# A change to a kernel

A Trainium2 kernel in raw Bass. Each change is traced through the code before it is run; then its result is given, and at the end why.

## The inputs

From the reference program:

~~~python
kernel_name = 'mk_seq_preln_d1_jaxref_r4_17151c'
_drawn_inputs = setup_inputs
def setup_inputs(seed: int=0):
    np.random.seed(seed)
    _w = jnp.asarray
    def _L0_attn_setup():
        import jax, jax.numpy as jnp
        import numpy as np
        DIM_MODEL = 512
        DQK = 64
        DV = 64
        NUM_HEADS = 32
        NUM_GROUPS = 8
        H_PER_G = NUM_HEADS // NUM_GROUPS
        ROPE_THETA = 10000.0
        RMS_EPS = 1e-06
        def _rope(x):
            d = x.shape[-1]
            s = x.shape[-2]
            inv_freq = 1.0 / ROPE_THETA ** (jnp.arange(0, d, 2, dtype=jnp.float32) / d)
            ang = jnp.arange(s, dtype=jnp.float32)[:, None] * inv_freq[None, :]
            cos, sin = (jnp.cos(ang), jnp.sin(ang))
            x1, x2 = (x[..., :d // 2], x[..., d // 2:])
            return jnp.concatenate([x1 * cos - x2 * sin, x2 * cos + x1 * sin], axis=-1)
        key = jax.random.key(seed)
        k1, k2, k3 = jax.random.split(key, 3)
        b, s = (2, 512)
        concat = NUM_HEADS * DQK + NUM_GROUPS * (DQK + DV)
        x = jax.random.normal(k1, (b, s, DIM_MODEL), dtype=jnp.float32)
        w_in = jax.random.normal(k2, (concat, DIM_MODEL), dtype=jnp.float32) * DIM_MODEL ** (-0.5)
        w_out = jax.random.normal(k3, (DIM_MODEL, NUM_HEADS * DV), dtype=jnp.float32) * (NUM_HEADS * DV) ** (-0.5)
        rms_w = jnp.ones((DIM_MODEL,), dtype=jnp.float32)
        return {'x': x, 'w_in': w_in, 'w_out': w_out, 'rms_w': rms_w}
    _L0_attn_in = _L0_attn_setup()
    def _L0_ffn_setup():
        import jax, jax.numpy as jnp
        import numpy as np
        D_MODEL = 512
        D_EXPERT = 2048
        EPS = 1e-08
        def ternary_quant(w):
            scale = jnp.mean(jnp.abs(w)) + EPS
            q = jnp.clip(jnp.round(w / scale), -1.0, 1.0) * scale
            return w + jax.lax.stop_gradient(q - w)
        key = jax.random.key(seed)
        k_x, k_up, k_gate, k_down = jax.random.split(key, 4)
        std_in = 1.0 / np.sqrt(D_MODEL)
        std_exp = 1.0 / np.sqrt(D_EXPERT)
        return {'x': jax.random.normal(k_x, (4, 512, D_MODEL), dtype=jnp.float32), 'W_up': jax.random.normal(k_up, (D_EXPERT, D_MODEL), dtype=jnp.float32) * std_in, 'W_gate': jax.random.normal(k_gate, (D_EXPERT, D_MODEL), dtype=jnp.float32) * std_in, 'W_down': jax.random.normal(k_down, (D_MODEL, D_EXPERT), dtype=jnp.float32) * std_exp}
    _L0_ffn_in = _L0_ffn_setup()
    _d = {'L0_attn_x': _L0_attn_in['x'], 'L0_attn_w_in': _L0_attn_in['w_in'], 'L0_attn_w_out': _L0_attn_in['w_out'], 'L0_attn_rms_w': _L0_attn_in['rms_w'], 'L0_ffn_W_up': _L0_ffn_in['W_up'], 'L0_ffn_W_gate': _L0_ffn_in['W_gate'], 'L0_ffn_W_down': _L0_ffn_in['W_down']}
    _x0 = _d['L0_attn_x']
    _d['L0_attn_x'] = jax.random.normal(jax.random.fold_in(jax.random.key(seed), 1), (1, 2048, 512), dtype=_x0.dtype)
    del _x0
    return _d
def setup_inputs(seed=0):
    import zlib
    import numpy as np
    out = dict(_drawn_inputs(seed))
    spreads = {'L0_attn_rms_w': (1.0, 0.6)}
    factors = {}
    for name, (base, spread) in spreads.items():
        noise = np.random.default_rng([zlib.crc32(name.encode()), seed]).standard_normal(out[name].shape)
        drawn = base * np.exp(spread * noise) if base else spread * noise
        out[name] = jnp.asarray(drawn.astype(out[name].dtype))
    for name, factor in factors.items():
        out[name] = (out[name] * factor).astype(out[name].dtype)
    return out
~~~

## The kernel

This version passes the check below. Parts that the changes do not touch are left out, as marked.

~~~python
import math
from contextlib import ExitStack
import numpy as np
import concourse.bass as bass
from concourse import mybir
F32 = mybir.dt.float32
F16 = mybir.dt.float16
BF16 = mybir.dt.bfloat16
ALU = mybir.AluOpType
ACT = mybir.ActivationFunctionType
AX = mybir.AxisListType
P = 128
S = 2048
D = 512
KT = D // P
TT = S // P
DH = 64
GROUPS = 8
HG = 4
ROPED = (HG + 1) * DH
GC = ROPED + DH
C = HG * GROUPS * DH
CT = C // P
CHUNK = 512
TPC = CHUNK // P
NCH = S // CHUNK
E = 2048
ET = E // P
# ... lines 29 to 41 left out
def normalise(nc, x, rms_w, resid_dram, yh, yl, ident, ahead):
    x_v = x[0].rearrange("(n p) d -> p n d", p=P)
    r_v = resid_dram.rearrange("(n p) d -> p n d", p=P)
    with ExitStack() as ctx:
# ... lines 46 to 60 left out
        pt = ctx.enter_context(nc.psum_tensor("n_pt", [P, TPC, KT, P], F32))
# ... lines 62 to 182 left out
        def _(pe):
            pe.wait_ge(ident_in, 16)
            for n in range(TT):
# ... lines 186 to 188 left out
                for k in range(KT):
                    last = nc.tensor.transpose(pt[:, n % TPC, k, :], y[:, n % TPC, k * P:(k + 1) * P], ident[:, :])
                last.then_inc(yt_ready, 1)
UNITS = NCH * HG
KEY_TILES = [TPC * (u // HG + 1) for u in range(UNITS)]
FIRST_STEP = [sum(KEY_TILES[:u]) for u in range(UNITS + 1)]
STEPS = FIRST_STEP[UNITS]
PIECES = STEPS
# ... lines 197 to 206 left out
HI_LAG = 5
QK_LOW_LAG = 6
TILES_KEPT = 4
HEAD = 3
POOL_STEPS = [i for i in range(STEPS) if i % 8 in (1, 3, 4, 6, 7)]
DVE_STEPS = [i for i in range(STEPS) if i not in POOL_STEPS]
DVE_HEAD, POOL_HEAD = (sum(i < HEAD for i in steps) for steps in (DVE_STEPS, POOL_STEPS))
def step_of(i):
    u = max(w for w in range(UNITS) if FIRST_STEP[w] <= i)
    return u, i - FIRST_STEP[u]
def first_query_tile(c, j):
    return max(0, j - TPC * c)
def score_bank(i):
    return i % SBANKS if i < STEPS - 1 else 1
def bank_before(i):
    return next(p for p in range(i - 1, i - 1 - 2 * SBANKS, -1) if score_bank(p % STEPS) == score_bank(i))
EXP_AHEAD = -min(bank_before(i) for i in range(SBANKS + 1))
def opening():
    idle = [(None, None, [])] * QK_LOW_LAG
    out = [(None, ("proj", 0, t), []) for t in range(TPC)] + idle
    out += [(None, ("proj", 0, TPC + i), [(0, 0, i)]) for i in range(KEY_TILES[0])]
    out += [(None, None, [(0, 1, i)]) for i in range(KEY_TILES[1])]
    return out
def slots():
    jobs = {}
    def place(slots, ahead, c):
        for t in range(TPC):
            jobs[slots[t * len(slots) // TPC]] = ("proj", ahead, TPC * c + t)
    first = FIRST_STEP
    place(range(first[2], first[5] - 2), 0, 2)
    place(range(first[6] + 4, first[9] - 1), 0, 3)
    place(range(first[10] + 2, first[13]), 1, 0)
    place(range(first[14], first[15] + 4), 1, 1)
    out = []
    for u in range(UNITS):
        n = KEY_TILES[u]
        ahead, w = divmod(u + 2, UNITS)
        m = KEY_TILES[w]
        for j in range(n):
            pieces = [(ahead, w, i) for i in range(m) if i * n // m == j]
# ... lines 247 to 262 stand in the diff
    last_proj = {}
    for n, (_, job, _) in enumerate(SLOTS):
        if job:
            last_proj[job[1], job[2] // TPC] = n
    timed = []
    for c in range(NCH):
        done = (FIRST_STEP[HG * (c + 1)] + LOW_OUT_LAG + 6) % STEPS
        behind = -int(c == NCH - 1)
        timed += [(done, ("turn", c, 0, behind)), (done + 4, ("store", c, 0, behind))]
    for (ahead, c), n in last_proj.items():
        for h in range(HG):
            before = UNITS * ahead + HG * (c - 2) + h
            free = FIRST_STEP[before + 1] + 1
            wanted = UNITS * ahead + HG * c + h - 2
            wanted = STEPS * (wanted // UNITS) + FIRST_STEP[wanted % UNITS]
            timed.append((max(n + QK_LOW_LAG + 2, free, wanted - 6), ("hh", c, h, ahead)))
        timed.append((n + QK_LOW_LAG + 4, ("k", c, 0, ahead)))
    for n, (_, _, pieces) in enumerate(SLOTS):
        for ahead, u, i in pieces:
            if i == KEY_TILES[u] - 1:
                timed.append((n + 2.5, ("lm", *divmod(u, HG), ahead)))
    wrapped = [(n - STEPS, (*item[:3], item[3] - 1)) if n >= STEPS else (n, item) for n, item in timed]
    return [item for _, item in sorted(wrapped, key=lambda e: e[0])]
TRANSFERS = transfers()
def slot(part, n):
    return part[n] if 0 <= n < len(part) else (None, None, [])
def attention(nc, w_in_t, w_out_t, attn_dram, yh, yl, ident, consts, cos, sin, wraw, raw):
    w_v = w_in_t.rearrange("g (k p) n -> p g k n", p=P)
    out_v = attn_dram.rearrange("x (c t) p (g a) q -> x g c p t (a q)", t=TPC, g=GROUPS)
    with ExitStack() as ctx:
        sb = lambda name, shape, dt: ctx.enter_context(nc.sbuf_tensor(name, shape, dt))
        sem = lambda name: ctx.enter_context(nc.semaphore(name))
        ident16, big, mask_kq, mask_qk = (consts[:, i, :] for i in range(4))
        wh = sb("wh", [P, KT, GC], F16)
        wl = sb("wl", [P, KT, GC], F16)
        rope_a = sb("rope_a", [P, TILES_KEPT, HG + 1, DH], F32)
        rope_b = sb("rope_b", [P, TILES_KEPT, HG + 1, DH], F32)
        qk_hi = sb("qk_hi", [P, 2, HG + 1, TPC, 2, DH], F16)
        qk_lo = sb("qk_lo", [P, 2, HG + 1, TPC, 2, DH], F16)
        k_hl = sb("k_hl", [P, 2, S], F16)
# ... lines 303 to 323 left out
        w_loaded = sem("w_loaded")
        w_high = sem("w_high")
        w_low = sem("w_low")
# ... lines 327 to 333 left out
        hh_in = [[sem(f"hh_in{b}{h}") for h in range(HG)] for b in range(2)]
        lm_in = [[sem(f"lm_in{b}{h}") for h in range(HG)] for b in range(2)]
        k_in = [sem(f"k_in{c}") for c in range(NCH)]
# ... lines 337 to 352 left out
        def wait_low(eng, g, i):
            if i in POOL_STEPS:
                eng.wait_ge(low_pool, g * len(POOL_STEPS) + POOL_STEPS.index(i) + 1)
            else:
                eng.wait_ge(low_dve, g * len(DVE_STEPS) + DVE_STEPS.index(i) + 1)
# ... lines 358 to 365 left out
        def _(sp):
            load_w = lambda g: sp.dma_start(wraw[:, :, :], w_v[:, g])\
                .then_inc(w_loaded, 16)
# ... lines 369 to 371 left out
            def query_high(g, c, h, ahead):
                gg = g + ahead
                sp.wait_ge(qk_high, gg * TT + TPC * (c + 1))
                if (before := UNITS * ahead + HG * (c - 2) + h) >= 0:
                    sp.wait_ge(exp_done, g * STEPS + FIRST_STEP[before + 1] + EXP_AHEAD)
                sp.dma_start_transpose(q_hh[:, c % 2, h, :].rearrange("p (t q) -> p t q", t=TPC),
                                       qk_hi[:, c % 2, h].rearrange("p t a d -> p (t a d)")).then_inc(hh_in[c % 2][h], 16)
            def query_low(g, c, h, ahead):
                gg = g + ahead
                sp.wait_ge(qk_low, gg * TT + TPC * (c + 1) + TILES_KEPT)
                sp.wait_ge(m_ready, gg * UNITS + HG * c + h + 1)
                if (before := UNITS * ahead + HG * (c - 2) + h) >= 0:
                    sp.wait_ge(exp_done, g * STEPS + FIRST_STEP[before + 1] + EXP_AHEAD)
                sp.dma_start_transpose(q_lm[:, c % 2, h, :].rearrange("p (t q) -> p t q", t=TPC),
                                       qk_lo[:, c % 2, h].rearrange("p t a d -> p (t a d)")).then_inc(lm_in[c % 2][h], 16)
            def keys(g, c, _, ahead):
                gg, side = g + ahead, (g + ahead) % 2
                sp.wait_ge(qk_high, gg * TT + TPC * (c + 1))
                sp.wait_ge(qk_low, gg * TT + TPC * (c + 1) + TILES_KEPT)
                for to, source in ((k_h1, qk_hi), (k_hl, qk_lo)):
                    sp.dma_start_transpose(to[:, side, c * CHUNK:(c + 1) * CHUNK].rearrange("p (t q) -> p t q", t=TPC),
                                           source[:, c % 2, HG].rearrange("p t a d -> p (t a d)")).then_inc(k_in[c], 16)
            def turn_out(g, c, _, behind):
                gg = g + behind
                if gg < 0:
                    return
                use = gg * NCH // 2 + c // 2
                sp.wait_ge(o_norm, gg * UNITS + HG * (c + 1) + 2)
                sp.wait_ge(o_stored[c % 2], 32 * use + 32)
                for x in range(2):
                    sp.dma_start_transpose(o_turn[:, c % 2, x].rearrange("p t (a q) -> p (t a) q", q=P),
                                           o_hl[:, c % 2, x].rearrange("p t h d -> p (t h d)")).then_inc(o_turned[c % 2], 16)
            def store(g, c, _, behind):
                gg = g + behind
                if gg < 0:
                    return
                use = gg * NCH // 2 + c // 2
                sp.wait_ge(o_turned[c % 2], 32 * use + 64)
                for x in range(2):
                    sp.dma_start(out_v[x, gg, c], o_turn[:, c % 2, x]).then_inc(o_stored[c % 2], 16)
            query_high(0, 0, 0, 0)
            keys(0, 0, 0, 0)
            query_high(0, 0, 1, 0)
            query_low(0, 0, 0, 0)
            for h in range(2, HG):
                query_high(0, 0, h, 0)
            query_low(0, 0, 1, 0)
            keys(0, 1, 0, 0)
            for h in range(HG):
# ... lines 421 to 443 stand in the diff
            def group(g, par, part):
                def side_read(kind, ahead, *arg):
                    if kind == "piece":
                        pe.wait_ge(maxs_used, (g + ahead) * PIECES + FIRST_STEP[arg[0]] + arg[1] + 1)
                    else:
                        pe.wait_ge(v_low, (g + ahead) * TT + arg[0] + 1)
                def take_bank(*item):
# ... lines 451 to 457 stand in the diff
                    if t == 0:
                        pe.wait_ge(w_low, (g + ahead + 1) * KT)
                    bank = take_bank("proj", ahead, t)
                    tok = slice(t * P, (t + 1) * P)
                    passes = [(yh, wh), (yh, wl), (yl, wh)]
                    for kt in range(KT):
                        for n, (a, b) in enumerate(passes):
                            last = nc.tensor.matmul(bank[:, 0:GC], a[:, kt, tok], b[:, kt, :],
                                                    start=(kt == 0 and n == 0), stop=(kt == KT - 1 and n == 2))
                    last.then_inc(misc_ready, 1)
                def max_piece(ahead, u, i):
                    c, h = divmod(u, HG)
                    t, kk = divmod(i, c + 1)
                    if i == 0:
                        pe.wait_ge(hh_in[c % 2][h], 16 * (2 * (g + ahead) + c // 2 + 1))
                        if h == 0:
                            pe.wait_ge(k_in[c], 32 * (g + ahead + 1))
                    bank = take_bank("piece", ahead, u, i)
                    width = CHUNK if kk < c else (t + 1) * P
                    last = nc.tensor.matmul(bank[:, 0:width], q_hh[:, c % 2, h, t * P:(t + 1) * P],
                                            k_hl[:, par ^ ahead, kk * CHUNK:kk * CHUNK + width], start=True, stop=(kk < c))
                    if kk == c:
                        last = nc.tensor.matmul(bank[:, width - P:width], big, mask_qk, start=False, stop=True)
                    last.then_inc(maxs_ready, 1)
                def scores(i, ahead=0):
                    gg, side = g + ahead, par ^ ahead
                    u, j = step_of(i)
                    c, h = divmod(u, HG)
                    if j == 0:
                        pe.wait_ge(lm_in[c % 2][h], 16 * (2 * gg + c // 2 + 1))
                    pe.wait_ge(exp_done, gg * STEPS + bank_before(i) + 1 + EXP_AHEAD)
                    r = first_query_tile(c, j)
                    diag = j >= TPC * c
                    keys = slice(j * P, (j + 1) * P)
                    out = sbank(i)[:, r * P:CHUNK]
                    nc.tensor.matmul(out, k_hl[:, side, keys], q_hh[:, c % 2, h, r * P:CHUNK], start=True, stop=False)
                    last = nc.tensor.matmul(out, k_h1[:, side, keys], q_lm[:, c % 2, h, r * P:CHUNK],
                                            start=False, stop=not diag)
                    if diag:
                        last = nc.tensor.matmul(sbank(i)[:, r * P:(r + 1) * P], big, mask_kq, start=False, stop=True)
                    last.then_inc(scores_ready, 1)
                def values(i):
                    u, j = step_of(i)
                    c = u // HG
                    if j == 0:
                        pe.wait_ge(o_out, g * UNITS + u + 1)
                    pe.wait_ge(exp_done, g * STEPS + i + 1 + EXP_AHEAD)
                    wait_low(pe, g, i)
                    for t in range(first_query_tile(c, j), TPC):
                        o = obank[:, t * VU:(t + 1) * VU]
                        weights = p_high[:, i % RING, t * P:(t + 1) * P]
                        nc.tensor.matmul(o, weights, v[:, par, j, 0:VU], start=(j == 0 and t == 0), stop=False,
                                         skip_group_check=True)
                        nc.tensor.matmul(o[:, 0:DH], weights, v[:, par, j, VL:VW], start=False, stop=False,
                                         skip_group_check=True)
                        last = nc.tensor.matmul(o, pl[:, i % RING, t * P:(t + 1) * P], v[:, par, j, 0:VU],
                                                start=False, stop=(j == TPC * c + t), skip_group_check=True)
                    last.then_inc(pv_done, 1)
                for step, job, pieces in part:
                    if step is not None and step >= HEAD:
                        scores(step)
                    for piece in pieces[:1]:
                        max_piece(*piece)
                    used = step - PV_LAG if step is not None else -1
                    starts_unit = used in FIRST_STEP
                    if used >= 0 and not starts_unit:
                        values(used)
                    if job:
                        project(*job[1:])
                    for piece in pieces[1:]:
# ... lines 528 to 545 stand in the diff
            def group(g, par, part):
                jobs_before = 0 if part is OPENING else len(OPENING_JOBS) + g * len(JOBS)
                def weights_high(ahead, kt):
                    if kt == 0:
                        act.wait_ge(w_loaded, (g + ahead + 1) * 16)
                    nc.scalar.activation(wh[:, kt, :], wraw[:, kt, :], ACT.Copy, scale=W_SCALE).then_inc(w_high, 1)
                def exps(i, ahead=0):
                    gg = g + ahead
                    u, j = step_of(i)
                    r = first_query_tile(u // HG, j)
                    act.wait_ge(scores_ready, gg * STEPS + i + 1)
                    if i >= RING or ahead:
                        act.wait_ge(pv_done, gg * STEPS + i - RING + 1)
                    nc.scalar.activation(p32[:, i % RING, r * P:CHUNK], sbank(i)[:, r * P:CHUNK], ACT.Exp,
                                         scale=SCALE).then_inc(exp_done, 1)
                def job_out(k, kind, ahead, *arg):
                    act.wait_ge(misc_ready, jobs_before + k + 1)
                    side = par ^ ahead
                    bank = side_bank(part, (kind, ahead, *arg))
                    t, = arg
                    nc.scalar.activation(v[:, side, t, 0:DH], bank[:, ROPED:GC], ACT.Copy,
                                         scale=1.0 / W_SCALE).then_inc(v_high, 1)
                def qk_high_part(ahead, t):
                    (c, tt), gg = divmod(t, TPC), g + ahead
                    act.wait_ge(roped_ready, gg * TT + t + 1)
                    if tt == 0 and (ahead or c >= 2):
                        for h in range(HG):
                            act.wait_ge(hh_in[c % 2][h], 16 * (2 * gg + c // 2))
                        act.wait_ge(k_in[(c - 2) % NCH], 32 * (gg + (c >= 2)))
                    turned = rope_a[:, t % TILES_KEPT]
                    nc.scalar.activation(qk_hi[:, c % 2, 0:HG, tt], turned[:, 0:HG].unsqueeze(2).broadcast_to([P, HG, 2, DH]),
                                         ACT.Copy)
                    nc.scalar.activation(qk_hi[:, c % 2, HG, tt, 0, :], turned[:, HG], ACT.Copy)
                    nc.scalar.activation(qk_lo[:, c % 2, HG, tt, 1, :], turned[:, HG], ACT.Copy).then_inc(qk_high, 1)
                def unit_high(u):
                    act.wait_ge(o_scaled, g * UNITS + u + 2)
                    wait_turned(act, g, u)
                    nc.scalar.activation(unit_part(0, u), onorm[:, u % 2], ACT.Copy).then_inc(o_high, 1)
                def unit_out(u):
                    act.wait_ge(pv_done, g * STEPS + FIRST_STEP[u + 1])
                    act.wait_ge(o_norm, g * UNITS + u + 1)
                    nc.scalar.activation(osb[:, u % 2].rearrange("p t w -> p (t w)"), obank, ACT.Copy).then_inc(o_out, 1)
                if part is OPENING:
                    for kt in range(KT):
                        weights_high(0, kt)
                k = 0
                for n in range(len(part) + 1):
                    step = slot(part, n)[0]
                    if job := slot(part, n - 1)[1]:
                        job_out(k, *job)
                        k += 1
                    if job := slot(part, n - HI_LAG)[1]:
                        qk_high_part(*job[1:])
# ... lines 599 to 620 stand in the diff
            nc.vector.memset(v[:, :, :, DH:DH + 1], 1.0).then_inc(ones_set, 1)
            for n, (s, ahead) in enumerate(((qk_low, TILES_KEPT), (exp_done, EXP_AHEAD),
                                             (o_out, 1), (o_norm, 1), (o_turned[0], 32), (o_turned[1], 32),
                                             (o_stored[0], 32), (o_stored[1], 32), (w_loaded, 16))):
                nc.vector.memset(credit[:, n:n + 1], 0.0).then_inc(s, ahead)
            nc.vector.memset(credit[:, 15:16], 0.0).then_inc(ones_set, 1)
            def group(g, par, part):
                def weights_low(ahead, kt):
                    dve.wait_ge(w_high, (g + ahead) * KT + kt + 1)
                    nc.vector.scalar_tensor_tensor(wl[:, kt, :], wraw[:, kt, :], W_SCALE, wh[:, kt, :], ALU.mult,
                                                   ALU.subtract).then_inc(w_low, 1)
                def low_part(i, ahead=0):
                    u, j = step_of(i)
                    r = first_query_tile(u // HG, j)
                    cols = slice(r * P, CHUNK)
                    dve.wait_ge(exp_done, (g + ahead) * STEPS + i + 1 + EXP_AHEAD)
                    nc.vector.tensor_tensor(pl[:, i % RING, cols], p32[:, i % RING, cols], p_high[:, i % RING, cols],
                                            ALU.subtract).then_inc(low_dve, 1)
                def reduce_piece(ahead, u, i):
                    gg, (c, h), n = g + ahead, divmod(u, HG), FIRST_STEP[u] + i
                    t, kk = divmod(i, c + 1)
                    width = CHUNK if kk < c else (t + 1) * P
                    dve.wait_ge(maxs_ready, gg * PIECES + n + 1)
                    nc.vector.reduce_max(mpart[:, u % 2, t, kk:kk + 1], side_bank(part, ("piece", ahead, u, i))[:, 0:width], AX.X)\
                        .then_inc(maxs_used, 1)
                    if i < KEY_TILES[u] - 1:
                        return
                    dve.wait_ge(maxs_used, gg * PIECES + n + 1)
                    if ahead or c >= 2:
                        dve.wait_ge(lm_in[c % 2][h], 16 * (2 * gg + c // 2))
                    nc.vector.reduce_max(qk_lo[:, c % 2, h, :, 1, 0:1].rearrange("p t a -> p (t a)"),
                                         mpart[:, u % 2, :, 0:c + 1], AX.X).then_inc(m_ready, 1)
                def out_of_bank(ahead, t):
                    gg, side, b = g + ahead, par ^ ahead, t % TILES_KEPT
                    bank = side_bank(part, ("proj", ahead, t))
                    halves = bank[:, 0:ROPED].rearrange("p (h a d) -> p h a d", h=HG + 1, a=2)
                    by_half = lambda a: a.rearrange("p (a d) -> p a d", a=2).unsqueeze(1).broadcast_to([P, HG + 1, 2, DH // 2])
                    roped = lambda a: a[:, b].rearrange("p h (a d) -> p h a d", a=2)
                    dve.wait_ge(v_high, gg * TT + t + 1)
                    dve.wait_ge(qk_low, gg * TT + t + 1)
                    nc.vector.tensor_tensor(roped(rope_a), halves, by_half(cos[:, t, :]), ALU.mult)
                    nc.vector.tensor_tensor(roped(rope_b), halves[:, :, ::-1, :], by_half(sin[:, t, :]), ALU.mult)\
                        .then_inc(rope_parts, 1)
                    nc.vector.scalar_tensor_tensor(v[:, side, t, VL:VW], bank[:, ROPED:GC], 1.0 / W_SCALE,
                                                   v[:, side, t, 0:DH], ALU.mult, ALU.subtract).then_inc(v_low, 1)
                def unit_reciprocal(u):
                    dve.wait_ge(o_out, g * UNITS + u + 1 + 1)
                    nc.vector.reciprocal(rden[:, u % 2, :].unsqueeze(2), osb[:, u % 2, :, DH:DH + 1])\
                        .then_inc(o_rden, 1)
                if part is OPENING:
                    for kt in range(KT):
                        weights_low(0, kt)
                for n in range(len(part) + LOW_LAG):
                    for piece in slot(part, n - 1)[2]:
# ... lines 675 to 681 stand in the diff
                    if job := slot(part, n - OUT_OF_BANK_LAG)[1]:
                        out_of_bank(*job[1:])
# ... lines 684 to 697 stand in the diff
            nc.gpsimd.memset(qk_lo[:, :, 0:HG, :, 1, :], 0.0).then_inc(rows_set, 1)
            nc.gpsimd.memset(qk_hi[:, :, HG, :, 1, 1:DH], 0.0).then_inc(rows_set, 1)
            nc.gpsimd.memset(qk_hi[:, :, HG, :, 1, 0:1], -1.0).then_inc(rows_set, 1)
            pool.wait_ge(ones_set, 2)
            def group(g, par, part):
                def low_part(i, ahead=0):
                    u, j = step_of(i)
                    r = first_query_tile(u // HG, j)
                    cols = slice(r * P, CHUNK)
                    pool.wait_ge(exp_done, (g + ahead) * STEPS + i + 1 + EXP_AHEAD)
                    nc.gpsimd.tensor_tensor(pl[:, i % RING, cols], p32[:, i % RING, cols], p_high[:, i % RING, cols],
                                            ALU.subtract).then_inc(low_pool, 1)
                def rope_sum(ahead, t):
                    b = t % TILES_KEPT
                    pool.wait_ge(rope_parts, (g + ahead) * TT + t + 1)
                    nc.gpsimd.tensor_tensor(rope_a[:, b], rope_a[:, b], rope_b[:, b], ALU.add).then_inc(roped_ready, 1)
                def qk_low_part(ahead, t):
                    (c, tt), gg = divmod(t, TPC), g + ahead
                    pool.wait_ge(qk_high, gg * TT + t + 1)
                    if tt == 0 and (ahead or c >= 2):
                        for h in range(HG):
                            pool.wait_ge(lm_in[c % 2][h], 16 * (2 * gg + c // 2))
                        pool.wait_ge(k_in[(c - 2) % NCH], 32 * (gg + (c >= 2)))
                    nc.gpsimd.tensor_tensor(qk_lo[:, c % 2, :, tt, 0, :], rope_a[:, t % TILES_KEPT], qk_hi[:, c % 2, :, tt, 0, :],
                                            ALU.subtract).then_inc(qk_low, 1)
                def unit_scale(u):
                    pool.wait_ge(o_out, g * UNITS + u + 1 + 1)
                    pool.wait_ge(o_rden, g * UNITS + u + 1)
                    nc.gpsimd.tensor_tensor(onorm[:, u % 2], osb[:, u % 2, :, 0:DH],
                                            rden[:, u % 2, :].unsqueeze(2).broadcast_to([P, TPC, DH]),
                                            ALU.mult).then_inc(o_scaled, 1)
                def unit_low(u):
                    pool.wait_ge(o_high, g * UNITS + u + 2)
                    wait_turned(pool, g, u)
                    nc.gpsimd.tensor_tensor(unit_part(1, u), onorm[:, u % 2], unit_part(0, u), ALU.subtract).then_inc(o_norm, 1)
                for n in range(len(part) + 2):
                    step = slot(part, n - 1)[0]
                    if step is not None:
                        if step in POOL_STEPS[POOL_HEAD:]:
                            low_part(step)
                        if step - OUT_LAG in FIRST_STEP[1:]:
                            unit_scale(FIRST_STEP.index(step - OUT_LAG) - 1)
                        if step - LOW_OUT_LAG in FIRST_STEP:
                            unit_low(FIRST_STEP.index(step - LOW_OUT_LAG) - 1)
                    if job := slot(part, n - SUM_LAG)[1]:
# ... lines 743 to 758 stand in the diff
    r_v = resid_dram.rearrange("(n p) d -> p n d", p=P)
    f_v = ffn_t.rearrange("m p n -> p m n")
    with ExitStack() as ctx:
        sb = lambda name, shape, dt: ctx.enter_context(nc.sbuf_tensor(name, shape, dt))
        sem = lambda name: ctx.enter_context(nc.semaphore(name))
        ones = sb("p_ones", [P, P], F32)
        mhalf = sb("p_mhalf", [P, 1], F32)
        wh = sb("p_wh", [P, CT, D], F16)
        wl = sb("p_wl", [P, CT, D], F16)
        att = sb("p_att", [P, 2, 2, CT, P], F16)
        stats = sb("p_stats", [P, 6], F32)
        mv = sb("p_mv", [P, 2], F32)
        veps = sb("p_veps", [P, 1], F32)
        rstd = sb("p_rstd", [P, 1], F32)
        ln = sb("p_ln", [P, D], F32)
        sums = sb("p_abs_sums", [P, 3, NQ], F32)
        total = sb("p_abs_total", [P, 3], F32)
        half = sb("p_half", [P, 3, 2], F32)
        below = sb("p_below", [P, 2, QN // 2], F16)
        credit = sb("p_credit", [P, 4], F32)
        ps = ctx.enter_context(nc.psum_tensor("p_ps", [P, 4, 512], F32))
        ybank = lambda b: ps[:, b, :]
        lbank = ps[:, 2, :]
        abank = ps[:, 3, :]
        by_tile = lambda bank: bank.rearrange("p (k n) -> p k n", k=4)
        raw_q = lambda q: raw[:, q * QN:(q + 1) * QN]
        halves = lambda r: slice(r * QN // 2, (r + 1) * QN // 2)
        raw_h = lambda r: raw[:, halves(r)]
        tern_h = lambda c, r: tern[:, bass.ds(c, 1), halves(r)].rearrange("p a n -> p (a n)")
        ones_set = sem("p_ones_set")
        half_set = sem("p_half_set")
        raw_in = [sem(f"p_raw_in{q}") for q in range(NQ)]
        raw_used = sem("p_raw_used")
        w_high = sem("p_w_high")
        z_in = sem("p_z_in")
        att_in = [sem(f"p_att_in{b}") for b in range(2)]
        y_ready = sem("p_y_ready")
        x2_ready = sem("p_x2_ready")
        stat = sem("p_stat")
        aggr = sem("p_aggr")
        var_ready = sem("p_var_ready")
# ... lines 800 to 811 left out
        def chunks(eng, steps):
            with eng.Fori(0, NCH - 2) as c:
# ... lines 814 to 848 left out
        def _(pe):
# ... lines 850 to 863 left out
            def steps(c, quantise, load_next, full):
                for t in range(TPC):
                    i = c * TPC + t
                    for q in range(NQ):
                        if t < TPC - 1:
                            project(c, t + 1, q)
                        elif full:
# ... lines 871 to 877 left out
                    for k in range(KT):
# ... lines 879 to 980 left out
def feed_forward(nc, tern, scale, x2, xh, xl, out):
    up = tern[:, 0, :].rearrange("p (k n) -> p k n", k=KT)
    gate = tern[:, 1, :].rearrange("p (k n) -> p k n", k=KT)
    down = tern[:, 2, :].rearrange("p (k n) -> p k n", k=ET)
    o_v = out[0].rearrange("(n p) d -> p n d", p=P)
    with ExitStack() as ctx:
# ... lines 987 to 992 left out
        hh = sb("f_hh", [P, ET, CHUNK], F16)
# ... lines 994 to 1010 left out
        def _(sp):
            with sp.Fori(0, TT) as i:
# ... lines 1013 to 1016 left out
        def _(pe):
            def product(bank, w, c, e):
                for k in range(KT):
                    for x in (xh, xl):
                        last = nc.tensor.matmul(bank, w[:, k, e * P:(e + 1) * P], x[:, k, bass.ds(c * CHUNK, CHUNK)],
                                                start=(k == 0 and x is xh), stop=(k == KT - 1 and x is xl))
# ... lines 1023 to 1028 left out
            def chunk(c, full):
# ... lines 1030 to 1034 left out
                for t in range(TPC):
                    pe.wait_ge(res_ready, c * TPC + t + 1)
                    for e in range(ET):
                        for h in (hh, hl):
                            last = nc.tensor.matmul(dbank(t), h[:, e, t * P:(t + 1) * P], down[:, e, :],
                                                    start=(e == 0 and h is hh), stop=(e == ET - 1 and h is hl))
                    last.then_inc(down_ready, 1)
            up_and_gate(0, 0)
            with pe.Fori(0, NCH - 1) as c:
# ... lines 1044 to 1046 left out
        def _(act):
            with act.Fori(0, NCH) as c:
# ... lines 1049 to 1055 left out
        def _(dve):
# ... lines 1057 to 1065 left out
            def high(c, e):
                dve.wait_ge(hid_ready, c * ET + e + 3)
                nc.vector.tensor_copy(hh[:, e, :], hid[:, e % 2, :]).then_inc(h_high, 1)
# ... lines 1069 to 1085 left out
            with dve.Fori(0, NCH - 1) as c:
# ... lines 1087 to 1089 left out
        def _(pool):
            with pool.Fori(0, NCH) as c:
                for e in range(ET):
                    pool.wait_ge(h_high, c * ET + e + 1)
                    nc.gpsimd.tensor_tensor(hl[:, e, :], hid[:, e % 2, :], hh[:, e, :], ALU.subtract).then_inc(h_low, 1)
def build(nc, x, w_in_t, w_out_t, rms_w, ffn_t, cos_dram, sin_dram, ident_dram, half_consts, out):
    resid = nc.dram_tensor("resid_scratch", (S, D), F32, kind="Internal").ap()
    attn = nc.dram_tensor("attn_scratch", (2, TT, P, CT, P), F16, kind="Internal").ap()
    with nc.sbuf_tensor("raw", [P, NW], F32) as raw, nc.sbuf_tensor("ident_sb", [P, P], F32) as ident:
        with ExitStack() as ctx:
            sb = lambda name, shape, dt: ctx.enter_context(nc.sbuf_tensor(name, shape, dt))
            yh = sb("yh", [P, KT, S], F16)
            yl = sb("yl", [P, KT, S], F16)
            consts = sb("consts", [P, 4, P], F16)
            cos = sb("cos_sb", [P, TT, DH], F32)
            sin = sb("sin_sb", [P, TT, DH], F32)
            wraw = sb("wraw", [P, KT, GC], F32)
            ahead = [(ident[:, :], ident_dram),
                     (wraw[:, :, :], w_in_t[0].rearrange("(k p) n -> p k n", p=P)),
                     (consts[:, :, :], half_consts),
                     (cos[:, :, :], cos_dram.rearrange("(n p) d -> p n d", p=P)),
                     (sin[:, :, :], sin_dram.rearrange("(n p) d -> p n d", p=P))]
            normalise(nc, x, rms_w, resid, yh, yl, ident, ahead)
            attention(nc, w_in_t, w_out_t, attn, yh, yl, ident, consts, cos, sin, wraw, raw[:, :])
        with ExitStack() as ctx:
            sb = lambda name, shape, dt: ctx.enter_context(nc.sbuf_tensor(name, shape, dt))
            tern = sb("tern", [P, 3, NW], F16)
            scale = sb("tern_scale", [P, 3], F32)
            x2 = sb("x2", [P, TT, D], F32)
            xh = sb("xh", [P, KT, S], F16)
            xl = sb("xl", [P, KT, S], F16)
            output_projection(nc, raw, ffn_t, ident, attn, resid, tern, scale, x2, xh, xl)
            feed_forward(nc, tern, scale, x2, xh, xl, out)
def shape_constants():
    inv_freq = (np.float32(1.0) / np.float32(10000.0) ** (np.arange(0, DH, 2, dtype=np.float32) / np.float32(DH)))
    ang = np.arange(S, dtype=np.float32)[:, None] * inv_freq.astype(np.float32)[None, :]
    cos, sin = np.cos(ang).astype(np.float32), np.sin(ang).astype(np.float32)
    big = np.float16(30000.0)
    key, query = np.arange(P)[:, None], np.arange(P)[None, :]
    half = np.stack([np.eye(P), np.eye(P) * big, np.where(key > query, -big, 0), np.where(query > key, -big, 0)], axis=1)
    unit = np.float32(QK_SCALE / W_SCALE)
    return (np.concatenate([cos, cos], 1) * unit, np.concatenate([-sin, sin], 1) * unit, np.eye(P, dtype=np.float32),
            half.astype(np.float16))
def kernel(L0_attn_x, L0_attn_w_in, L0_attn_w_out, L0_attn_rms_w, L0_ffn_W_up, L0_ffn_W_gate, L0_ffn_W_down):
    import concourse.bacc as bacc
    from concourse.bass_utils import run_bass_kernel_spmd
    w = np.asarray(L0_attn_w_in)
# ... lines 1137 to 1143 stand in the diff
    arrays = {
        "x": np.asarray(L0_attn_x), "w_in_t": by_group.transpose(0, 2, 1), "w_out_t": np.asarray(L0_attn_w_out).T,
        "rms_w": np.asarray(L0_attn_rms_w), "ffn_t": ffn_t, "cos": cos, "sin": sin, "ident": ident, "half_consts": half,
    }
    arrays = {n: np.ascontiguousarray(a) for n, a in arrays.items()}
    nc = bacc.Bacc("TRN2", target_bir_lowering=False, num_devices=1)
    args = [nc.dram_tensor(n, a.shape, mybir.dt.from_np(a.dtype), kind="ExternalInput").ap() for n, a in arrays.items()]
    out = nc.dram_tensor("out", (1, S, D), F32, kind="ExternalOutput").ap()
    build(nc, *args, out)
    return run_bass_kernel_spmd(nc, [arrays], core_ids=[0]).results[0]["out"]
~~~

## The check

Each version is built for the chip and then run in the instruction-level simulator with its race detector on. The run must end, and the outputs must be finite and agree with the reference within bounds. A version can fail by a data race, a semaphore race, a deadlock, NaN or inf, wrong values, a read of memory that it has not written, or a refusal by the build. The simulator fills memory that was never written with NaN and refuses most reads of bytes that still belong to an earlier tile.

## Change 1, to the kernel above

~~~diff
--- before.py
+++ after.py
@@ -247,16 +247,22 @@
             out.append((FIRST_STEP[u] + j, jobs.get(FIRST_STEP[u] + j), pieces))
     return out
 OPENING = opening()
+SLOTS = slots()
+FINAL = [(step, job if job and not job[1] else None, [piece for piece in pieces if not piece[0]])
+         for step, job, pieces in SLOTS]
 LAST = []
-SLOTS = slots()
 JOBS = [job for _, job, _ in SLOTS if job]
 def side_work(part):
     return [item for _, job, pieces in part
             for item in [("piece", *p) for p in pieces[:1]] + ([job] if job else []) + [("piece", *p) for p in pieces[1:]]]
 OPENING_SIDE = side_work(OPENING)
 SLOTS_SIDE = side_work(SLOTS)
+FINAL_SIDE = side_work(FINAL)
 def side_of(part):
-    return OPENING_SIDE if part is OPENING else SLOTS_SIDE
+    return OPENING_SIDE if part is OPENING else SLOTS_SIDE if part is SLOTS else FINAL_SIDE
+def every_group(group):
+    for g in range(GROUPS):
+        group(g, g % 2, SLOTS if g < GROUPS - 1 else FINAL)
 OPENING_JOBS = [job for _, job, _ in OPENING if job]
 W_SPLIT = {FIRST_STEP[9] + 3 * kt: kt for kt in range(KT)}
 def transfers():
@@ -421,23 +427,27 @@
                 if ("hh", 1, h, 1) in TRANSFERS:
                     query_high(0, 1, h, 0)
             for g in range(GROUPS):
-                sp.wait_ge(w_low, (g + 1) * KT)
-                load_w(g + 1)
+                final = g == GROUPS - 1
+                if not final:
+                    sp.wait_ge(w_low, (g + 1) * KT)
+                    load_w(g + 1)
                 sp.wait_ge(exp_done, g * STEPS + EXP_AHEAD)
                 for kind, c, *arg in TRANSFERS:
+                    if final and arg[1] == 1:
+                        continue
                     {"turn": turn_out, "store": store, "hh": query_high, "lm": query_low, "k": keys}[kind](g, c, *arg)
             turn_out(GROUPS, NCH - 1, 0, -1)
             store(GROUPS, NCH - 1, 0, -1)
-            sp.wait_ge(w_loaded, 16 * (GROUPS + 1))
+            sp.wait_ge(w_loaded, 16 * GROUPS)
             sp.wait_ge(w_out_in, 16)
             for s in o_stored:
                 sp.wait_ge(s, 32 * NCH // 2 * GROUPS + 32)
             for c in range(2):
                 for h in range(HG):
-                    sp.wait_ge(hh_in[c][h], 16 * 2 * GROUPS + (16 if ("hh", c, h, 1) in TRANSFERS else 0))
-                    sp.wait_ge(lm_in[c][h], 16 * 2 * GROUPS + (16 if ("lm", c, h, 1) in TRANSFERS else 0))
+                    sp.wait_ge(hh_in[c][h], 16 * 2 * GROUPS)
+                    sp.wait_ge(lm_in[c][h], 16 * 2 * GROUPS)
             for c in range(NCH):
-                sp.wait_ge(k_in[c], 32 * GROUPS + (32 if c < 2 else 0))
+                sp.wait_ge(k_in[c], 32 * GROUPS)
         @block.tensor
         def _(pe):
             pe.wait_ge(ones_set, 2)
@@ -451,7 +461,7 @@
                     r = side_of(part).index(item)
                     if r >= SIDE:
                         side_read(*side_of(part)[r - SIDE])
-                    elif part is SLOTS:
+                    elif part is not OPENING:
                         side_read("piece", 0, 1, KEY_TILES[1] - 1)
                     return side_bank(part, item)
                 def project(ahead, t):
@@ -528,18 +538,16 @@
                         max_piece(*piece)
                     if starts_unit:
                         values(used)
-                if part is SLOTS:
+                if part is not OPENING:
                     for i in range(STEPS - PV_LAG, STEPS):
-                        if i >= STEPS - HEAD:
+                        if i >= STEPS - HEAD and part is SLOTS:
                             scores(i - (STEPS - HEAD), ahead=1)
                         values(i)
                 else:
                     for i in range(HEAD):
                         scores(i)
             group(0, 0, OPENING)
-            with pe.Fori(0, GROUPS // 2) as pair:
-                for par in range(2):
-                    group(pair * 2 + par, par, SLOTS)
+            every_group(group)
         @block.scalar
         def _(act):
             act.wait_ge(ones_set, 2)
@@ -599,22 +607,20 @@
                     if step is not None:
                         if step >= HEAD:
                             exps(step)
-                        if step in W_SPLIT:
+                        if step in W_SPLIT and part is SLOTS:
                             weights_high(1, W_SPLIT[step])
                     if step is not None and step - OUT_LAG in FIRST_STEP[1:]:
                         unit_out(FIRST_STEP.index(step - OUT_LAG) - 1)
                     if step is not None and step - HIGH_LAG in FIRST_STEP:
                         unit_high(FIRST_STEP.index(step - HIGH_LAG) - 1)
-                for i in range(HEAD if part is not LAST else 0):
+                for i in range(HEAD if part in (OPENING, SLOTS) else 0):
                     exps(i, ahead=int(part is SLOTS))
-                if part is SLOTS:
+                if part in (SLOTS, FINAL):
                     unit_out(UNITS - 1)
                 if part is LAST:
                     unit_high(-1)
             group(0, 0, OPENING)
-            with act.Fori(0, GROUPS // 2) as pair:
-                for par in range(2):
-                    group(pair * 2 + par, par, SLOTS)
+            every_group(group)
             group(GROUPS, 0, LAST)
         @block.vector
         def _(dve):
@@ -675,7 +681,7 @@
                         reduce_piece(*piece)
                     step = slot(part, n - 1)[0]
                     if step is not None:
-                        if step in W_SPLIT:
+                        if step in W_SPLIT and part is SLOTS:
                             weights_low(1, W_SPLIT[step])
                     if slot(part, n - LOW_LAG)[0] in DVE_STEPS[DVE_HEAD:]:
                         low_part(slot(part, n - LOW_LAG)[0])
@@ -684,14 +690,12 @@
                     step = slot(part, n - 2)[0]
                     if step is not None and step - OUT_LAG in FIRST_STEP[1:]:
                         unit_reciprocal(FIRST_STEP.index(step - OUT_LAG) - 1)
-                for i in DVE_STEPS[:DVE_HEAD]:
+                for i in DVE_STEPS[:DVE_HEAD if part in (OPENING, SLOTS) else 0]:
                     low_part(i, ahead=int(part is SLOTS))
-                if part is SLOTS:
+                if part in (SLOTS, FINAL):
                     unit_reciprocal(UNITS - 1)
             group(0, 0, OPENING)
-            with dve.Fori(0, GROUPS // 2) as pair:
-                for par in range(2):
-                    group(pair * 2 + par, par, SLOTS)
+            every_group(group)
         @block.gpsimd
         def _(pool):
             nc.gpsimd.memset(onorm[:, 1], 0.0).then_inc(o_scaled, 1)
@@ -743,16 +747,14 @@
                         rope_sum(*job[1:])
                     if job := slot(part, n - QK_LOW_LAG)[1]:
                         qk_low_part(*job[1:])
-                for i in POOL_STEPS[:POOL_HEAD if part is not LAST else 0]:
+                for i in POOL_STEPS[:POOL_HEAD if part in (OPENING, SLOTS) else 0]:
                     low_part(i, ahead=int(part is SLOTS))
-                if part is SLOTS:
+                if part in (SLOTS, FINAL):
                     unit_scale(UNITS - 1)
                 if part is LAST:
                     unit_low(-1)
             group(0, 0, OPENING)
-            with pool.Fori(0, GROUPS // 2) as pair:
-                for par in range(2):
-                    group(pair * 2 + par, par, SLOTS)
+            every_group(group)
             group(GROUPS, 0, LAST)
 def output_projection(nc, raw, ffn_t, ident, attn_dram, resid_dram, tern, scale, x2, xh, xl):
     a_v = attn_dram.rearrange("x n p k q -> p x n k q")
@@ -1137,7 +1139,6 @@
     nq, nk = C, GROUPS * DH
     by_group = np.concatenate([w[:nq].reshape(GROUPS, HG * DH, D), w[nq:nq + nk].reshape(GROUPS, DH, D),
                                w[nq + nk:].reshape(GROUPS, DH, D)], axis=1)
-    by_group = np.concatenate([by_group, by_group[:1]])
     ffn_t = np.stack([np.asarray(m).T.reshape(-1, P, m.shape[0]).transpose(1, 0, 2).reshape(P, -1)
                       for m in (L0_ffn_W_up, L0_ffn_W_gate, L0_ffn_W_down)])
     cos, sin, ident, half = shape_constants()
~~~

### Trace

1. The hunks in order.
   - Tables: `SLOTS = slots()` moves up. `FINAL` is `SLOTS` without jobs and pieces of ahead 1. `FINAL_SIDE`, a three-way `side_of` and `every_group` are new.
   - SP: the last group skips `load_w(g + 1)` and items with `arg[1] == 1`. Closing waits drop for `w_loaded`, `hh_in`, `lm_in`, `k_in`.
   - PE: the `elif` wait in `take_bank` and the value tail run for any part except `OPENING`. Ahead scores run only for `SLOTS`. `Fori` becomes `every_group`.
   - ACT: weight splitting at `W_SPLIT` steps only in `SLOTS`; head exps in `OPENING` and `SLOTS`; `unit_out(15)` in `SLOTS` and `FINAL`.
   - DVE and Pool: the same pattern for `weights_low`, head `low_part`, `unit_reciprocal(15)` and `unit_scale(15)`.
   - Host: the ninth copy in `by_group` is gone.

2. Tables. KEY_TILES is 4, 8, 12, 16, four of each, so STEPS = 4*40 = 160. FIRST_STEP[2]=8, [5]=24, [6]=32, [9]=60, [10]=72, [13]=112, [14]=128, [15]=144. Jobs: ahead 0, c=2 over range(8, 22); ahead 0, c=3 over range(36, 59); ahead 1, c=0 at 74, 83, 93, 102; ahead 1, c=1 at 128, 133, 138, 143. A job is `("proj", ahead, t)`, so `job[1]` is ahead; a piece is `(ahead, u, i)`, so `piece[0]` is ahead. FINAL keeps tiles 8 to 15 and pieces of units 2 to 15, and still has 160 slots. `slots()` needs only names defined above it.

3. Can `part in (OPENING, SLOTS)` match FINAL by equality? `in` compares lists by value. FINAL has None at slot 74 where SLOTS has a job, and OPENING's steps are all None. LAST is empty, equal to none of the others. Membership therefore means what identity would.

4. Weights. `load_w(g + 1)` runs for g = 0..6 and reads groups 1 to 7; group 0 arrives through `w_in_t[0]` in `build`. With eight groups in `by_group`, index 7 is the last and in bounds. `w_loaded` is a credit of 16 plus 7*16 = 128, and the closing wait is `16 * GROUPS` = 128. ACT's last wait, g=6 ahead 1, is 8*16 = 128. The last `w_low` wait, PE g=6 ahead 1 tile 0, is 8*KT = 32: opening 4 plus seven groups of 4. W_SPLIT slots 60 to 69 precede job slot 74. In g=7 neither ACT nor DVE touches `wraw`, so the two sides match.

5. Do the transfer totals fit the new closing waits? Each needs one run per group and unit.
   - "hh" c=0: max of 110, free (61 to 97), wanted-6 = 122, 138, 154, 158. All lie below 160, so ahead 1. Opening runs 4 and g=0..6 run the rest: 8 per head. c=2 gives 8 more: 16*16 = `16 * 2 * GROUPS`.
   - "hh" c=1: wanted = unit 18+h, so h=0 gives 168-6 = 162 and later heads more. All wrap to ahead 0 and run in g=0..7; the opening's conditional call adds none. With c=3 that is 16.
   - "lm" (0,1): the last piece sits at i*16//4 = 12 of unit 15, slot 156, plus 2.5 = 158.5, ahead 1, unwrapped. Opening's `query_low(0, 0, 1, 0)` plus seven is 8. Units (0,0), (0,1) are the only ahead ones; the others run eight times at ahead 0.
   - "k" c=0 at 112 and c=1 at 153, ahead 1; opening does both, then seven: 8*32 = `32 * GROUPS`. c=2, 3 run at ahead 0, eight times.
   No closing wait is above its total or below it.

6. Does the skip drop something group 7 needs? `kind, c, *arg` leaves `arg = [h, ahead]`, so `arg[1]` is ahead, and for "turn" and "store" it is behind, never 1. Wrapped items for group 7's own c=1 queries carry ahead 0 and stay.

7. Side banks. SLOTS and FINAL give different r from slot 74 on, because ahead jobs vanish between ahead-0 pieces. Could PE and its readers then use different banks? PE, ACT and DVE all call `side_bank(part, item)` with the same part. The body of `side_bank` is left out; PE's reuse wait goes through `side_of(part)[r - SIDE]`, which now selects FINAL_SIDE. That wait names a FINAL item, which really is read in g=7: `maxs_used` or `v_low` reaches it. Had SLOTS_SIDE been used, an ahead item would never be read; `else FINAL_SIDE` closes that.

8. First FINAL items, r < SIDE: `side_read("piece", 0, 1, 3)` waits `maxs_used >= 7*160 + 4 + 3 + 1`, reached by g=6's ahead piece at slot 156. The last ahead projection sits at slot 143, and DVE takes its bank out before reaching that piece's reduction unless `OUT_OF_BANK_LAG`, whose value is left out, exceeds 13. The boundary between groups 6 and 7 has the same item list at its start as every earlier one, since ahead work begins only at 74.

9. Job counters. `jobs_before = 8 + 16*g`; g=7 gives 120, and k runs 0 to 7 up to 128. PE increments `misc_ready` 8 + 7*16 + 8 = 128 times. `roped_ready`, `qk_high` and `qk_low` in g=7 need up to 7*16+16 = 128 tiles: 8 opening, 112, 8. These reach their targets.

10. Steps. Head steps 0..2 of group 7 get scores, exps and low parts from g=6 at ahead=1. FINAL does 3..159 and the value tail. `pv_done` totals 8*160 = 1280, as `unit_out(15)` in g=7 asks. `low_dve` and `low_pool` totals are 8 times their list lengths, matching `wait_low` at g=7. Does anything ask `exp_done` beyond 1280 + EXP_AHEAD? PE's `values(159)` asks 7*160+160+EXP_AHEAD, exactly the total; SP's ahead-0 items ask at most `FIRST_STEP[before + 1]` inside group 7.

11. The tail of the outputs. `o_scaled`: 1 from the memset plus 128 = 129; LAST's `unit_high(-1)` at g=8 asks 8*16-1+2 = 129. `unit_reciprocal(15)` asks `o_out` 7*16+17 = 129: credit 1 plus 128. `o_norm`: credit 1, dummy unit -1, 128 real = 130; the final `turn_out` asks 7*16+16+2 = 130. FINAL includes `unit_out`, `unit_reciprocal` and `unit_scale` for unit 15, so none of these starves.

12. Unrolling. `g` was an expression in pair and is now an int; `par = g % 2` gives the same side, so `k_hl[:, par ^ ahead]` is unchanged. SP already ran with ints, and OPENING ran the same closures with int 0. Semaphore targets take the same values. Instruction streams grow about four times; the Trainium skill describes instruction fetch by blocks and gives no total limit that this reaches. No buffer grows.

13. Removed accesses: after g=6 nothing writes `wh`, `wl`, the far side of `v` or `k_h1`, or head slots of `p32`. Group 7 reads side 1, filled in g=6 (ahead) and g=7. No read is left without its writer.

14. Weighing: the riskiest new thing is the shifted bank numbering in FINAL; `side_of(part)` with `else FINAL_SIDE` gives writer, readers and reuse wait one list. All closing counts balance. What remains is the unseen bodies of `side_bank` and `wait_turned`. The forecast is a pass.

Verdict before the run: it passes the check (chance of passing: 91 in 100).

### Result

The version passed the check. It also gave the right result on a Trainium2 chip.

## Why change 1 passed

A near version deadlocked:

~~~text
DeadlockException: Deadlock detected!
simulate(): machine quiescent with 5 timeline(s) still parked — deadlock:
  The program has branches, so an instruction said to be still to come may never run.
  Core 0: SP is stuck at I-1661 (EventSemaphore, just after kernel.py:417): w_loaded (Sem129) is 128 and must be >= 144. Everything found on this core that adds to it has run; DVE I-32227 (Memset, kernel.py:631) is the last in program order.
[cut]
~~~

From that version to this one:

~~~diff
--- before.py
+++ after.py
@@ -439,5 +439,5 @@
             turn_out(GROUPS, NCH - 1, 0, -1)
             store(GROUPS, NCH - 1, 0, -1)
-            sp.wait_ge(w_loaded, 16 * GROUPS + 16)
+            sp.wait_ge(w_loaded, 16 * GROUPS)
             sp.wait_ge(w_out_in, 16)
             for s in o_stored:
~~~

In group 7 `if not final:` skips the load, so `load_w(g + 1)` runs for g = 0 to 6. Each run adds 16 to `w_loaded`, and the DVE memset loop adds 16 of credit for group 0's weights, which `build` loads through `w_in_t[0]`. The total is 16 + 7*16 = 128, exactly what `sp.wait_ge(w_loaded, 16 * GROUPS)` asks. ACT never asks more: its last wait, in group 6 with ahead 1, is 8*16 = 128.

The near version differs only in that wait, `16 * GROUPS + 16` = 144. The message gives SP stuck with `w_loaded (Sem129) is 128 and must be >= 144`, and says that everything found that adds to it has run. The missing 16 is the increment of the removed ninth load. The other four parked timelines are not named in the printed part; likely they wait for SP at the end of the block.

The rule comes from the code and the message: a wait above the sum of all increments never passes. The other skipped transfers balance the same way, at 256 for each `hh_in` and `lm_in` head and 256 for each `k_in`. In `FINAL` the reuse waits for r >= SIDE take their items from `FINAL_SIDE`, which holds only items that group 7 does read. The passing version gave the right result on the chip; the near version on a chip is not run.

The trace in hindsight. Step 4 decided it: it summed `w_loaded` to 128 against the closing wait of 128, and the near run shows the same 128. Step 5 did the same for the transposes, and steps 7 to 11 for side banks and output counts.

Step 13 is false where it says that after g=6 nothing writes "head slots of p32". `exps` writes `p32[:, i % RING, ...]` for steps 3 to 159 of group 7, and 160 slots of 2 KiB would not fit a partition, so the ring wraps onto those slots. Only the ahead exps of steps 0 to 2 are gone. Its conclusion stands.

Steps 7, 8 and 14 left `side_bank`, `OUT_OF_BANK_LAG` and `wait_turned` open as unprinted. The pass settles these for this version in the simulator.

To carry over. When the last trip of a loop stops issuing its prefetch, sum every increment of each affected semaphore, initial credits included, and compare the sum with each closing wait. Check as well that waits which look items up in a work list use the shortened list for that trip.
